# A change to a kernel

A Trainium2 kernel in raw Bass. Each change is traced through the code before it is run; then its result is given, and at the end why.

## The inputs

From the reference program:

~~~python
kernel_name = 'mk_seq_preln_d1_jaxref_r4_557a3c'
_drawn_inputs = setup_inputs
def setup_inputs(seed: int=0):
    np.random.seed(seed)
    _w = jnp.asarray
    def _L0_attn_setup():
        import jax, jax.numpy as jnp
        import numpy as np
        EMBED_DIM = 256
        N_HEADS = 16
        HEAD_DIM = EMBED_DIM // N_HEADS
        MAX_REL = 128
        B, S = (4, 256)
        key = jax.random.key(seed)
        ks = jax.random.split(key, 10)
        sc = 1.0 / np.sqrt(EMBED_DIM)
        return {'q': jax.random.normal(ks[0], (B, S, EMBED_DIM), jnp.float32), 'Wq': jax.random.normal(ks[1], (EMBED_DIM, EMBED_DIM), jnp.float32) * sc, 'bq': jax.random.normal(ks[2], (EMBED_DIM,), jnp.float32) * 0.02, 'Wk': jax.random.normal(ks[3], (EMBED_DIM, EMBED_DIM), jnp.float32) * sc, 'bk': jax.random.normal(ks[4], (EMBED_DIM,), jnp.float32) * 0.02, 'Wv': jax.random.normal(ks[5], (EMBED_DIM, EMBED_DIM), jnp.float32) * sc, 'bv': jax.random.normal(ks[6], (EMBED_DIM,), jnp.float32) * 0.02, 'Wo': jax.random.normal(ks[7], (EMBED_DIM, EMBED_DIM), jnp.float32) * sc, 'bo': jax.random.normal(ks[8], (EMBED_DIM,), jnp.float32) * 0.02, 'rel_table': jax.random.normal(ks[9], (2 * MAX_REL + 1, HEAD_DIM), jnp.float32) * 0.02}
    _L0_attn_in = _L0_attn_setup()
    def _L0_ffn_setup():
        import jax, jax.numpy as jnp
        import numpy as np
        E, H, I = (8, 256, 1024)
        B, S = (4, 512)
        key = jax.random.key(seed)
        k0, k1, k2, k3 = jax.random.split(key, 4)
        s = 0.02
        return {'hidden_states': jax.random.normal(k0, (B, S, H), dtype=jnp.float32), 'w1': jax.random.normal(k1, (E, H, I), dtype=jnp.float32) * s, 'b1': jnp.zeros((E, I), dtype=jnp.float32), 'w2': jax.random.normal(k2, (E, I, H), dtype=jnp.float32) * s, 'b2': jnp.zeros((E, H), dtype=jnp.float32), 'wr': jax.random.normal(k3, (H, E), dtype=jnp.float32) * s, 'br': jnp.zeros((E,), dtype=jnp.float32)}
    _L0_ffn_in = _L0_ffn_setup()
    _d = {'L0_attn_q': _L0_attn_in['q'], 'L0_attn_Wq': _L0_attn_in['Wq'], 'L0_attn_bq': _L0_attn_in['bq'], 'L0_attn_Wk': _L0_attn_in['Wk'], 'L0_attn_bk': _L0_attn_in['bk'], 'L0_attn_Wv': _L0_attn_in['Wv'], 'L0_attn_bv': _L0_attn_in['bv'], 'L0_attn_Wo': _L0_attn_in['Wo'], 'L0_attn_bo': _L0_attn_in['bo'], 'L0_attn_rel_table': _L0_attn_in['rel_table'], 'L0_ffn_w1': _L0_ffn_in['w1'], 'L0_ffn_b1': _L0_ffn_in['b1'], 'L0_ffn_w2': _L0_ffn_in['w2'], 'L0_ffn_b2': _L0_ffn_in['b2'], 'L0_ffn_wr': _L0_ffn_in['wr'], 'L0_ffn_br': _L0_ffn_in['br']}
    _x0 = _d['L0_attn_q']
    _d['L0_attn_q'] = jax.random.normal(jax.random.fold_in(jax.random.key(seed), 1), (2, 2048, 256), dtype=_x0.dtype)
    del _x0
    return _d
def setup_inputs(seed=0):
    import zlib
    import numpy as np
    out = dict(_drawn_inputs(seed))
    spreads = {'L0_ffn_b1': (0.0, 0.409), 'L0_ffn_b2': (0.0, 0.1), 'L0_ffn_br': (0.0, 0.1)}
    factors = {'L0_attn_bq': 24.828, 'L0_attn_bk': 64.0, 'L0_attn_rel_table': 8.0}
    for name, (base, spread) in spreads.items():
        noise = np.random.default_rng([zlib.crc32(name.encode()), seed]).standard_normal(out[name].shape)
        drawn = base * np.exp(spread * noise) if base else spread * noise
        out[name] = jnp.asarray(drawn.astype(out[name].dtype))
    for name, factor in factors.items():
        out[name] = (out[name] * factor).astype(out[name].dtype)
    return out
~~~

## The kernel

This version passes the check below. Parts that the changes do not touch are left out, as marked.

~~~python
import concourse.bass as bass
from concourse import mybir
from contextlib import ExitStack
fp32 = mybir.dt.float32
bf16 = mybir.dt.bfloat16
fp16 = mybir.dt.float16
i32 = mybir.dt.int32
u32 = mybir.dt.uint32
ALU = mybir.AluOpType
ACT = mybir.ActivationFunctionType
AX = mybir.AxisListType
ds = bass.ds
P = 128
B, S, E = 2, 2048, 256
H, D = 16, 16
MAXREL = 128
NREL = 2 * MAXREL + 1
N = B * S
NT = N // P
ST = S // P
BH = B * H
NE, FI = 8, 1024
EPS = 1e-5
Q_PARTS = ("h", "m", "l", "h", "m", "h")
K_PARTS = ("h", "h", "h", "m", "m", "l")
PR = len(Q_PARTS) * D
R_LEFT, R_MAX, R_RIGHT = PR, PR + 3, PR + 5
QR = PR + 8
EXT = S // 4 - 1
VC = 32
EC = 4 * P
NC_ = N // EC
SLOT_TILES = NT + NE - 1
SLOTS = (SLOT_TILES + 1) * P
def sem_wait(eng, sem, value):
    if isinstance(value, int) and value <= 0:
        return
    eng.wait_ge(sem, value)
def wait_apart(eng, sem, value, tick):
    sem_wait(eng, sem, value)
    eng.sem_inc(tick, 1)
def rounds(eng, n, body):
    body(0)
    if n > 1:
        with eng.Fori(1, n) as i:
            body(i)
def project(nc, io, hbm):
    with ExitStack() as ctx:
        sb = lambda n, s, d=fp32: ctx.enter_context(nc.sbuf_tensor(n, s, d))
        sem = lambda n: ctx.enter_context(nc.semaphore(n))
# ... lines 51 to 65 left out
        v = sb("p_v", [P, 2, H, 4, VC])
        relt = sb("p_relt", [D, NREL])
        rele = sb("p_rele", [D, EXT + 1])
        relz = sb("p_relz", [D, P])
# ... lines 70 to 73 left out
        pt = ctx.enter_context(nc.psum_tensor("p_pt", [P, 2, EC], fp32))
        pq = ctx.enter_context(nc.psum_tensor("p_pq", [P, 2, EC], fp32))
        pk = ctx.enter_context(nc.psum_tensor("p_pk", [P, 2, EC], fp32))
        pv = ctx.enter_context(nc.psum_tensor("p_pv", [P, 4, E], fp32))
# ... lines 78 to 91 left out
        STORES = 2 * 6 * 2 + 1
        with nc.Block() as block:
            @block.sync
            def _(sp):
                def load(k, c):
                    sp.dma_start(x[:, k], x_h[:, ds(c, 1)].rearrange("p c t e -> p (c t) e")).then_inc(x_in[k], 16)
# ... lines 98 to 105 left out
                def stores(i):
                    for k in range(2):
                        c = 2 * i + k
                        for n, split, rows in (("q", q_split, Q_PARTS), ("k", k_split, K_PARTS)):
                            for w, need in (("h", 1), ("m", 3), ("l", 4)):
                                sp.wait_ge(split, 4 * c + need)
                                for r, which in enumerate(rows):
                                    if which == w:
# ... lines 114 to 119 left out
                def loads(i):
                    for k in range(2):
                        sp.wait_ge(xn_done, 8 * i + 4 * k + 4)
                        load(k, 2 * i + k + 2)
# ... lines 124 to 132 left out
            def _(pool):
# ... lines 134 to 169 left out
                for r, w in enumerate(K_PARTS):
                    pool.dma_start(hbm["rel"][D * r:D * r + D, :], relp[w][:]).then_inc(rel_stored, 16)
                pool.wait_ge(rel_stored, 16 * len(K_PARTS))
                pool.wait_ge(flags_stored, 16 * (QR - PR + SLOTS // (8 * P)))
            @block.scalar
            def _(act):
                act.wait_ge(weights_in, 96)
                act.activation(bk4[:], bk[:], ACT.Copy, scale=D ** -0.5).then_inc(bk4_done, 1)
                act.wait_ge(bk4_done, 1)
                act.wait_ge(eps_done, 1)
                def chunk(i):
                    for k in range(2):
# ... lines 182 to 184 left out
                        act.wait_ge(turned, c + 1)
                        act.activation(xt[:, k], pt[:], ACT.Copy).then_inc(xt_done, 1)
                        act.wait_ge(q_done, c + 1)
                        sem_wait(act, q_split, i * 8 + 4 * k - 4)
# ... lines 189 to 222 left out
            def _(dve):
                dve.memset(eps[:], EPS).then_inc(eps_done, 1)
                dve.memset(relz[:], 0.0).then_inc(rel_done, 1)
                def norm(k, c):
# ... lines 227 to 236 left out
                    for t in range(4):
                        dve.tensor_scalar(xn[:, k, t], x[:, k, t], mv[:, k, t, 0:1], rs[:, k, t:t + 1],
                                          ALU.subtract, ALU.mult).then_inc(xn_done, 1)
                def split(k, i):
                    c = 2 * i + k
                    f, r = full["q"][:, k], rest["q"]
# ... lines 243 to 259 left out
                edge = MAXREL - 1
                dve.tensor_copy(rele[:, edge:edge + NREL], relt[:]).then_inc(rel_done, 1)
                dve.tensor_scalar(rele[:, 0:edge], relz[:, 0:edge], relt[:, 0:1], None, ALU.add).then_inc(rel_done, 1)
                dve.tensor_scalar(rele[:, edge + NREL:EXT + 1], relz[:, 0:EXT + 1 - edge - NREL],
                                  relt[:, NREL - 1:NREL], None, ALU.add).then_inc(rel_done, 1)
                dve.wait_ge(rel_done, 4)
                dve.tensor_copy(relp["h"][:], rele[:]).then_inc(rel_done, 1)
# ... lines 267 to 274 left out
                def chunk(i):
                    for k in range(2):
                        norm(k, 2 * i + k)
                    for k in range(2):
                        split(k, i)
                rounds(dve, NC_ // 2, chunk)
def scratch(nc):
    def dram(name, shape, dt):
        return nc.dram_tensor(name, shape, dt, kind="Internal").ap()
    return {
        "q": dram("q_stack", [H, QR, N], bf16),
        "k": dram("k_stack", [H, QR, N], bf16),
        "v": dram("v_blocks", [H, P, NT, VC], fp32),
        "rel": dram("rel_stack", [PR, EXT + 1], bf16),
        "x1": dram("x_attended", [N, E], fp32),
        "xn": dram("x_normal", [N, E], fp32),
# ... lines 291 to 293 left out
def far(nc, hbm, ctxn):
    with ExitStack() as ctx:
        sb = lambda n, s, d=fp32: ctx.enter_context(nc.sbuf_tensor(n, s, d))
        sem = lambda n: ctx.enter_context(nc.semaphore(n))
        def row_units(j):
            tiles = [i for i in range(ST) if abs(i - j) > 1]
            n = len(tiles)
            cuts = [round(x * n / 4) for x in range(5)]
            return [tiles[a:b] for a, b in zip(cuts, cuts[1:])]
        def runs(tiles, brk):
            out = []
            for at, i in enumerate(tiles):
                if out and out[-1][0] + out[-1][1] == i and not brk(i):
                    out[-1] = (out[-1][0], out[-1][1] + 1, out[-1][2])
                else:
                    out.append((i, 1, at))
            return out
        ROWT = ST - 2
        NU = 4 * ST
        ident = sb("f_ident", [P, P])
        rel = sb("f_rel", [PR, EXT + 1], bf16)
        q = sb("f_q", [QR, B, S], bf16)
        kl = sb("f_kl", [QR, B, S], bf16)
        kr = sb("f_kr", [QR, B, S], bf16)
        v = sb("f_v", [P, B, ST, VC])
        mq, mk = sb("f_mq", [PR, B, S], bf16), sb("f_mk", [PR, B, S], bf16)
        pb = [sb(f"f_p{i}", [P, ROWT * P]) for i in range(2)]
        os = sb("f_os", [P, 4, P])
        top, top_all, top_rel = sb("f_top", [P, B, 4, ST]), sb("f_top_all", [P, B, ST]), sb("f_top_rel", [P, B, ST])
        terms = sb("f_terms", [P, B, 3, ST])
        GR = 3 * ST
        rest = sb("f_rest", [GR, P])
        part = {w: sb(f"f_t{w}", [GR, B, P], bf16) for w in "hml"}
        sc = [ctx.enter_context(nc.psum_tensor(f"f_sc{i}", [P, 4 * P], fp32)) for i in range(2)]
        m = [ctx.enter_context(nc.psum_tensor(f"f_m{i}", [P, 512], fp32)) for i in range(4)]
        o = ctx.enter_context(nc.psum_tensor("f_o", [P, 4, P], fp32))
        ot = ctx.enter_context(nc.psum_tensor("f_ot", [P, 4, P], fp32))
        ident_done, ones_done, rel_in = sem("f_ident_done"), sem("f_ones_done"), sem("f_rel_in")
        stacks_in, guards_in, m_in, stored = ([sem(f"f_{n}{k}") for k in range(B)] for n in ("in", "guards_in", "m_in", "stored"))
        scored, exps, summed, os_done, turned, ctx_done = (sem(f"f_{n}") for n in ("scored", "exps", "summed", "os_d", "turned", "ctx_d"))
        tick_pe, tick_sp = sem("f_tick_pe"), sem("f_tick_sp")
        to_take, taken, guard_done, guard_turned, split = (
            sem(f"f_{n}") for n in ("to_take", "taken", "guard_d", "guard_turned", "split_d"))
        steps = [st for j in range(ST) for st in [("keys", j, x) for x in range(4)] + [("rel", j, 0)]]
        step_of = {st: i for i, st in enumerate(steps)}
        STEPS = len(steps)
        RING = 4
        reads_before = lambda i: i + sum(kind == "rel" for kind, *_ in steps[:i])
        READS = reads_before(STEPS)
        def heads(body):
            def passes(eng):
                body(None, 0, 0, None)
                body(None, 1, 1, 0)
                for k in range(B):
                    body(k, k, k + 2, k + 1)
                with eng.Fori(1, H - 1) as h:
                    for k in range(B):
                        body(2 * h + k, k, 2 * h + k + 2, 2 * h + k + 1)
                body(BH - 2, 0, None, BH - 1)
                body(BH - 1, 1, None, None)
            return passes
        def rounds_of(pair, k):
            return pair // 2 + 1 if isinstance(pair, int) else (pair - k) // 2 + 1
        with nc.Block() as block:
            @block.sync
            def _(sp):
                flat = lambda ap: ap.rearrange("r h t -> r (h t)")
                at = lambda n, rows, h, k: flat(hbm[n].rearrange("h r t -> r h t")[rows, ds(h, 1), k * S:(k + 1) * S])
                def load_m(h, k):
                    sp.dma_start(mq[:, k], at("q", slice(0, PR), h, k)).then_inc(m_in[k], 16)
                    sp.dma_start(mk[:, k], at("k", slice(0, PR), h, k)).then_inc(m_in[k], 16)
                def load_far(h, k):
                    sp.dma_start(kl[0:PR, k], at("k", slice(0, PR), h, k)).then_inc(stacks_in[k], 16)
                    sp.dma_start(kr[0:PR, k], at("k", slice(0, PR), h, k)).then_inc(stacks_in[k], 16)
                    sp.dma_start(q[0:PR, k], at("q", slice(0, PR), h, k)).then_inc(stacks_in[k], 16)
                    sp.dma_start(v[:, k], hbm["v"].rearrange("h p t c -> p h t c")[:, ds(h, 1), k * ST:(k + 1) * ST]
                                 .rearrange("p h t c -> p (h t) c")).then_inc(stacks_in[k], 16)
                def guards(h, k, pair):
                    wait_apart(sp, split, 4 * pair + 4, tick_sp)
                    for a, row, parts in ((0, R_LEFT, "hml"), (1, R_MAX, "hm"), (2, R_RIGHT, "hml")):
                        for y, w in enumerate(parts):
                            to = hbm["q"][ds(h, 1), row + y, k * S:(k + 1) * S].rearrange("h (t x) -> (h t) x", x=P)
                            sp.dma_start(to, part[w][a * ST:(a + 1) * ST, k]).then_inc(stored[k], 16)
                    wait_apart(sp, stored[k], 16 * GUARD_DMAS * (h + 1), tick_sp)
                    sp.dma_start(q[PR:QR, k], at("q", slice(PR, QR), h, k)).then_inc(guards_in[k], 16)
                GUARD_DMAS = 8
                sp.dma_start(rel[:], hbm["rel"]).then_inc(rel_in, 16)
                load_m(0, 0)
                load_m(0, 1)
                load_far(0, 0)
                sp.wait_ge(to_take, STEPS)
                load_m(1, 0)
                guards(0, 0, 0)
                def during(h, k, m_next=True, far_next=True):
                    n = 2 * h + k
                    nk, nh = 1 - k, h + k
                    if m_next:
                        wait_apart(sp, to_take, STEPS * (n + 2), tick_sp)
                        load_m(nh + 1, nk)
                    if far_next:
                        wait_apart(sp, summed, ST * n, tick_sp)
                        load_far(nh, nk)
                        guards(nh, nk, n + 1)
# ... lines 397 to 407 left out
            def _(pool):
                make_ident(pool, ident, ident_done)
            @block.tensor
            def _(pe):
# ... lines 412 to 414 left out
                def scores(n, k, j, x):
                    u = 4 * j + x
                    sem_wait(pe, exps, NU * n + u - 1)
                    for i, w, place in runs(row_units(j)[x], lambda i: False):
                        side = kl if j < i else kr
                        mm = pe.matmul(sc[u % 2][:, place * P:(place + w) * P], side[:, k, j * P:(j + 1) * P],
                                       q[:, k, i * P:(i + w) * P], start=True, stop=True)
                    mm.then_inc(scored, 1)
                def products(n, k, j):
                    pe.wait_ge(exps, NU * n + 4 * j + 4)
                    if j == 0:
                        sem_wait(pe, os_done, n)
                    for i, w, place in runs([i for i in range(ST) if abs(i - j) > 1], lambda i: i % 4 == 0):
                        g, c = i // 4, i % 4
                        mm = pe.matmul(o[32 * g:32 * g + 32, c:c + w], v[:, k, j], pb[j % 2][:, place * P:(place + w) * P],
                                       start=j == 0, stop=True, skip_group_check=True)
                    mm.then_inc(summed, 1)
                def turn(n):
                    pe.wait_ge(os_done, n + 1)
                    if not isinstance(n, int) or n < BH - 1:
                        sem_wait(pe, split, 4 * (n + 1) + 2)
                    sem_wait(pe, ctx_done, n)
                    for c in range(4):
                        mm = pe.transpose(ot[:, c], os[:, c], ident[:])
                    mm.then_inc(turned, 1)
                def turn_guards(g, k, n):
                    if n is not None:
                        sem_wait(pe, ctx_done, n)
                    wait_apart(pe, guard_done, 2 * g + 2, tick_pe)
                    pe.transpose(ot[0:GR, 0], terms[:, k].rearrange("p a t -> p (a t)"), ident[:])\
                        .then_inc(guard_turned, 1)
                def step(g, k, st):
                    i = step_of[st]
                    kind, t, quarter = st
                    sem_wait(pe, taken, READS * (g - 1) + reads_before(i - RING + 1 + STEPS) if i < RING else READS * g + reads_before(i - RING + 1))
                    if kind == "keys":
                        mm = pe.matmul(m[i % RING][:], mq[:, k, t * P:(t + 1) * P], mk[:, k, quarter * 512:(quarter + 1) * 512], start=True, stop=True)
                    else:
                        mm = pe.matmul(m[i % RING][:, 0:NREL], mq[:, k, t * P:(t + 1) * P],
                                       rel[:, MAXREL - 1:MAXREL - 1 + NREL], start=True, stop=True)
                    mm.then_inc(to_take, 1)
                def body(n, k, g, gs):
                    if n is not None:
                        pe.wait_ge(stacks_in[k], 64 * rounds_of(n, k))
                        pe.wait_ge(guards_in[k], 16 * rounds_of(n, k))
                    if g is not None:
                        pe.wait_ge(m_in[k], 32 * rounds_of(g, k))
                    for j in range(ST):
                        def keys_steps(*quarters):
                            if g is not None:
                                for x in quarters:
                                    step(g, k, ("keys", j, x))
                        if n is not None:
                            scores(n, k, j, 0)
                            if j == 1 and not (isinstance(n, int) and n == 0):
                                turn(n - 1)
                            if j == 4 and gs is not None:
                                turn_guards(gs, 1 - k, n)
                        elif j == 4 and gs is not None:
                            turn_guards(gs, 1 - k, n)
                        keys_steps(0, 1)
                        if n is not None:
                            scores(n, k, j, 1)
                            if j:
                                products(n, k, j - 1)
                            elif not (isinstance(n, int) and n == 0):
                                products(n - 1, 1 - k, ST - 1)
                            scores(n, k, j, 2)
                        keys_steps(2, 3)
                        if n is not None:
                            scores(n, k, j, 3)
                        if g is not None:
                            step(g, k, ("rel", j, 0))
                heads(body)(pe)
                products(BH - 1, 1, ST - 1)
                turn(BH - 1)
            @block.scalar
            def _(act):
                def copy_sums(n):
                    act.wait_ge(summed, ST * n + ST)
                    sem_wait(act, turned, n)
                    act.activation(os[:], o[:], ACT.Copy).then_inc(os_done, 1)
                def body(n, k, g, gs):
                    for j in range(ST):
                        if n is not None:
                            sem_wait(act, summed, ST * n + j - 1)
                        at = 0
                        for x in range(4):
                            if n is not None:
                                u = 4 * j + x
                                w = len(row_units(j)[x]) * P
                                act.wait_ge(scored, NU * n + u + 1)
                                act.activation(pb[j % 2][:, at:at + w], sc[u % 2][:, 0:w], ACT.Exp).then_inc(exps, 1)
                                at += w
                        if j == 0 and n is not None and not (isinstance(n, int) and n == 0):
                            copy_sums(n - 1)
                heads(body)(act)
                copy_sums(BH - 1)
            @block.vector
            def _(dve):
                dve.memset(kl[PR:QR], 0.0).then_inc(ones_done, 1)
                dve.memset(kr[PR:QR], 1.0).then_inc(ones_done, 1)
                dve.wait_ge(ones_done, 2)
                dve.memset(kl[PR:R_RIGHT], 1.0).then_inc(ones_done, 1)
                dve.memset(kr[PR:R_MAX], 0.0).then_inc(ones_done, 1)
                def step(g, k, st):
                    i = step_of[st]
                    kind, t, quarter = st
                    dve.wait_ge(to_take, STEPS * g + i + 1)
                    if kind == "keys":
                        dve.tensor_reduce(top[:, k, quarter, t:t + 1], m[i % RING][:], AX.X, ALU.max).then_inc(taken, 1)
                    else:
                        dve.tensor_reduce(top_rel[:, k, t:t + 1], m[i % RING][:, 0:NREL], AX.X, ALU.max).then_inc(taken, 1)
                        dve.tensor_copy(terms[:, k, 0:3:2, t], m[i % RING][:, 0:NREL:NREL - 1]).then_inc(taken, 1)
                def guard(g, k, stage):
                    if stage == 0:
                        dve.wait_ge(taken, READS * g + READS)
                        dve.tensor_reduce(top_all[:, k], top[:, k].rearrange("p q t -> p t q"), AX.X, ALU.max).then_inc(guard_done, 1)
                    else:
                        dve.wait_ge(guard_done, 2 * g + 1)
                        dve.scalar_tensor_tensor(out=terms[:, k, 1], in0=top_all[:, k], scalar=-1.0, in1=top_rel[:, k],
                                                 op0=ALU.mult, op1=ALU.subtract).then_inc(guard_done, 1)
                def split_guard(g, k, stage):
                    h, mid, low = (part[w][:, k] for w in "hml")
                    if stage == 0:
                        dve.wait_ge(guard_turned, g + 1)
                        sem_wait(dve, stored[k], 128 * (rounds_of(g, k) - 1))
                        dve.tensor_copy(h, ot[0:GR, 0]).then_inc(split, 1)
                        return
                    dve.wait_ge(split, 4 * g + stage)
                    if stage == 1:
                        dve.tensor_tensor(rest[:], ot[0:GR, 0], h, ALU.subtract).then_inc(split, 1)
                    elif stage == 2:
                        dve.tensor_copy(mid, rest[:]).then_inc(split, 1)
                    else:
                        dve.tensor_tensor(low, rest[:], mid, ALU.subtract).then_inc(split, 1)
                def sums(h, k, n):
                    dve.wait_ge(turned, n + 1)
                    c = ctxn[:, ds(h, 1), k].rearrange("p h (g c) x -> p (h g) c x", c=4)
                    dve.tensor_copy(c, ot[:].rearrange("p c (g x) -> p g c x", g=4)[:, :, :, 0:D + 1]).then_inc(ctx_done, 1)
                def body(n, k, g, gs):
                    if g is not None:
                        sem_wait(dve, guard_turned, g - 1)
                    for j in range(ST):
                        if g is not None:
                            for x in range(4):
                                step(g, k, ("keys", j, x))
                                if x == 1 and j == 0 and gs is not None:
                                    guard(gs, 1 - k, 0)
                            step(g, k, ("rel", j, 0))
                        elif j == 0 and gs is not None:
                            guard(gs, 1 - k, 0)
                        if j == 0 and gs is not None:
                            guard(gs, 1 - k, 1)
                        if j == 2 and n is not None and not (isinstance(n, int) and n == 0):
                            prev = (n - 1) // 2 if isinstance(n, int) else ((n - k) // 2 if k else (n - 2) // 2)
                            sums(prev, 1 - k, n - 1)
                        if gs is not None and 5 <= j <= 8:
                            split_guard(gs, 1 - k, j - 5)
                heads(body)(dve)
                sums(H - 1, 1, BH - 1)
                dve.wait_ge(ctx_done, BH)
def near(nc, hbm, ctxn):
    with ExitStack() as ctx:
        sb = lambda n, s, d=fp32: ctx.enter_context(nc.sbuf_tensor(n, s, d))
        sem = lambda n: ctx.enter_context(nc.semaphore(n))
        ident = sb("n_ident", [P, P])
        rel = sb("n_rel", [PR, EXT + 1], bf16)
        kw = [sb(f"n_k{i}", [QR, H, B, 3 * P], bf16) for i in range(2)]
        qw = [sb(f"n_q{i}", [QR, H, B, P], bf16) for i in range(2)]
        vw = [sb(f"n_v{i}", [P, H, B, 3, VC]) for i in range(2)]
        HALF = P // 2
        HB, QB = BH // 2, HALF // 2
        pb = [sb(f"n_p{i}", [P, 2, 2, 2, HB, QB]) for i in range(2)]
        G = BH // 4
        os = sb("n_os", [P, G, P])
        sc = ctx.enter_context(nc.psum_tensor("n_sc", [P, 2, 2, HB, QB], fp32))
        o = ctx.enter_context(nc.psum_tensor("n_o", [P, G, P], fp32))
        ot = ctx.enter_context(nc.psum_tensor("n_ot", [P, G, P], fp32))
# ... lines 594 to 596 left out
        DMAS = 6
        SLOTS_OF = lambda edge: (1, 2) if edge == 0 else (0, 1) if edge == 1 else (0, 1, 2)
        first_step = lambda I: 0 if isinstance(I, int) and I == 0 else 3 * I - 1
        first_pb = lambda buf, edge: 1 if edge is None and buf == 0 else 0
        def tiles(eng, body):
            body(0, 0, 0)
            with eng.Fori(0, ST // 2 - 1) as i:
                for j in range(2):
                    body(2 * i + 1 + j, (1 + j) % 2, None)
            body(ST - 1, 1, 1)
        with nc.Block() as block:
            @block.sync
            def _(sp):
                def load(I, buf, edge):
                    lo = 1 if edge == 0 else 0
                    w = 2 if edge in (0, 1) else 3
                    t0 = I - 1 + lo
                    for b in range(B):
                        sp.dma_start(kw[buf][:, :, b, lo * P:(lo + w) * P],
                                     hbm["k"].rearrange("h r t -> r h t")[:, :, ds(t0 * P + b * S, w * P)]).then_inc(tile_in[buf], 16)
                        sp.dma_start(qw[buf][:, :, b],
                                     hbm["q"].rearrange("h r t -> r h t")[:, :, ds(I * P + b * S, P)]).then_inc(tile_in[buf], 16)
                        sp.dma_start(vw[buf][:, :, b, lo:lo + w],
                                     hbm["v"].rearrange("h p t c -> p h t c")[:, :, ds(t0 + b * ST, w)]).then_inc(tile_in[buf], 16)
                sp.dma_start(rel[:], hbm["rel"]).then_inc(rel_in, 16)
                load(0, 0, 0)
                load(1, 1, None)
                def next_load(I, buf, edge):
                    sp.wait_ge(summed, first_step(I - 1))
                    load(I, buf, edge)
# ... lines 627 to 632 left out
            def _(pool):
                pool.memset(ident[:], 0.0).then_inc(ident_done, 1)
                pool.wait_ge(ident_done, 1)
                pool.affine_select(out=ident[:], in_=ident[:], compare_op=ALU.not_equal, fill=1.0, base=0,
                                   pattern=[[-1, P]], channel_multiplier=1).then_inc(ident_done, 1)
            @block.tensor
            def _(pe):
                pe.wait_ge(ident_done, 2)
                pe.wait_ge(rel_in, 16)
                def scores(buf, s, slot, u):
                    kb, qb = kw[buf], qw[buf]
                    for half in range(2):
# ... lines 645 to 652 left out
                        for i in range(HALF):
                            col = (slot - 1) * P - (s * HALF + i) + 2 * MAXREL - 1
                            mm = pe.matmul(sc[:, half, i // QB, :, i % QB], rel[:, col:col + P],
                                           qb[0:PR, hs, :, s * HALF + i].rearrange("r h b -> r (h b)"),
                                           start=False, stop=True, skip_group_check=True)
                        mm.then_inc(scored, 1)
                def products(I, buf, slot, n, which, step):
                    pe.wait_ge(exps, 4 * step + 4)
                    if n == 0:
                        sem_wait(pe, os_done, I)
                    for g in range(G):
                        for x in range(4):
                            bh = 4 * g + x
                            mm = pe.matmul(o[32 * x:32 * x + 32, g], vw[buf][:, bh // B, bh % B, slot],
                                           pb[which][:, bh // HB, :, :, bh % HB, :].rearrange("p s y q -> p (s y) q"),
                                           start=(n == 0 and g % 4 == 0), stop=True, skip_group_check=True)
                    mm.then_inc(summed, 1)
                def turn(I):
                    sem_wait(pe, os_done, I + 1)
                    sem_wait(pe, ctx_done, I)
                    for g in range(G):
                        mm = pe.transpose(ot[:, g], os[:, g], ident[:])
                    mm.then_inc(turned, 1)
                def tile(I, buf, edge):
                    pe.wait_ge(tile_in[buf], 16 * DMAS if isinstance(I, int) and I < 2 else (I - buf) * (8 * DMAS) + 16 * DMAS)
                    slots, step, p0 = SLOTS_OF(edge), first_step(I), first_pb(buf, edge)
                    for n, slot in enumerate(slots):
                        scores(buf, 0, slot, 2 * (step + n))
                        if n:
                            products(I, buf, slots[n - 1], n - 1, (p0 + n - 1) % 2, step + n - 1)
                        elif edge != 0:
                            products(I - 1, 1 - buf, 2, 2, (p0 + 1) % 2, step - 1)
                        if n == 1 and edge != 0:
                            turn(I - 1)
                        scores(buf, 1, slot, 2 * (step + n) + 1)
# ... lines 688 to 691 left out
            def _(act):
                def tile(I, buf, edge):
                    p0 = first_pb(buf, edge)
                    for n in range(len(SLOTS_OF(edge))):
                        step = first_step(I) + n
                        sem_wait(act, summed, step - 1)
                        for s in range(2):
                            for half in range(2):
                                act.wait_ge(scored, 4 * step + 2 * s + half + 1)
                                act.activation(pb[(p0 + n) % 2][:, half, s], sc[:, half], ACT.Exp).then_inc(exps, 1)
                tiles(act, tile)
            @block.vector
            def _(dve):
                def tile(I, buf, edge):
                    dve.wait_ge(summed, first_step(I) + len(SLOTS_OF(edge)))
                    sem_wait(dve, turned, I)
                    dve.tensor_copy(os[:], o[:]).then_inc(os_done, 1)
                    dve.wait_ge(turned, I + 1)
                    c = ctxn[:, :, :, ds(I, 1), :].rearrange("p h b t c -> p (h b t) c")
                    dve.tensor_tensor(c, ot[:].rearrange("p g (x c) -> p (g x) c", c=VC)[:, :, 0:D + 1], c, ALU.add).then_inc(ctx_done, 1)
                tiles(dve, tile)
                dve.wait_ge(ctx_done, ST)
WS = 64.0
def make_ident(pool, ident, done):
    pool.memset(ident[:], 0.0).then_inc(done, 1)
    pool.wait_ge(done, 1)
    pool.affine_select(out=ident[:], in_=ident[:], compare_op=ALU.not_equal, fill=1.0, base=0,
                       pattern=[[-1, P]], channel_multiplier=1).then_inc(done, 1)
def combine(nc, io, hbm, ctxn, w1, w2, logits):
    with ExitStack() as ctx:
        sb = lambda n, s, d=fp32: ctx.enter_context(nc.sbuf_tensor(n, s, d))
        sem = lambda n: ctx.enter_context(nc.semaphore(n))
# ... lines 724 to 736 left out
        ps = lambda n, s: ctx.enter_context(nc.psum_tensor(n, s, fp32))
# ... lines 738 to 746 left out
        tick_sp = sem("c_tick_sp")
        count = lambda i, b: B * i + b + 1
        def stages(tile, weights=None, load=None):
            def passes(eng):
                def both(e, first=False):
                    if load and not first:
                        load(e)
                    for k in range(2):
                        i = 2 * e + k
                        tile(i, True, not isinstance(i, int) or i >= 1, not isinstance(i, int) or i >= 2)
                        if weights:
                            weights(e, k)
                both(0, True)
                both(1)
                with eng.Fori(2, NE) as e:
                    both(e)
                tile(ST, False, True, True)
                tile(ST + 1, False, False, True)
            return passes
        x_h = io["L0_attn_q"].rearrange("b (t p) e -> p b t e", p=P)
        with nc.Block() as block:
            @block.sync
            def _(sp):
# ... lines 770 to 773 left out
                def load(i):
                    for b in range(B):
                        if not isinstance(i, int):
                            wait_apart(sp, done["xb"], count(i - 1, b), tick_sp)
                        sp.dma_start(x[:, b], x_h[:, b, ds(i, 1)].rearrange("p t e -> p (t e)")).then_inc(x_in[b], 16)
                def stores(i):
                    for b in range(B):
                        sp.wait_ge(done["x1"], count(i, b))
                        sp.dma_start(hbm["x1"].rearrange("(b t p) e -> p b t e", p=P, b=B)[:, b, ds(i, 1)].rearrange("p t e -> p (t e)"),
                                     x1[:, b]).then_inc(stored[b], 16)
                        sp.wait_ge(done["xn"], count(i, b))
                        sp.dma_start(hbm["xn"].rearrange("(b t p) e -> p b t e", p=P, b=B)[:, b, ds(i, 1)].rearrange("p t e -> p (t e)"),
                                     xn[:, b]).then_inc(stored[b], 16)
# ... lines 787 to 794 left out
            def _(pool):
                make_ident(pool, ident, ident_done)
                pool.wait_ge(ident_done, 2)
                pool.wait_ge(consts_in, 64)
                def tile(i):
                    for b in range(B):
                        pool.wait_ge(x_in[b], 16 * i + 16)
                        sem_wait(pool, done["x1"], B * i + b - 1 if not isinstance(i, int) else 0)
                        pool.tensor_tensor(xb[:, b], x[:, b], bo[:], ALU.add).then_inc(done["xb"], 1)
                rounds(pool, ST, tile)
            @block.scalar
            def _(act):
                act.wait_ge(eps_done, 1)
                def load(e, k):
                    act.dma_start(raw[0][:].rearrange("p (c n) -> p c n", c=2) if k == 0 else raw[1][:].rearrange("p (c n) -> p c n", c=8),
                                  io["L0_ffn_w1" if k == 0 else "L0_ffn_w2"][ds(e, 1)].rearrange("a (c p) n -> p (a c) n", p=P))\
                       .then_inc(raw_in[k], 16)
                for k in range(2):
                    load(0, k)
                def tile(i, stage_a, stage_b, stage_c):
                    for b in range(B) if stage_c else ():
                        act.wait_ge(done["xnp"], count(i - 2, b))
                        sem_wait(act, done["lp"], count(i - 3, b))
                        act.activation(xnt[:, b], pn[b][:], ACT.Copy).then_inc(done["xnt"], 1)
                    for b in range(B) if stage_b else ():
                        act.wait_ge(done["mv"], count(i - 1, b))
                        sem_wait(act, done["rs"], count(i - 2, b))
                        act.activation(sd[:, b:b + 1], mv[:, b, 1:2], ACT.Sqrt, bias=eps[:]).then_inc(done["sd"], 1)
                    for b in range(B) if stage_a else ():
                        act.wait_ge(done["ctp"], count(i, b))
                        sem_wait(act, done["o"], count(i - 1, b))
                        act.activation(ct[:, b], pc[b][:], ACT.Copy).then_inc(done["ct"], 1)
                def weights(e, k):
                    act.wait_ge(raw_in[k], 16 * e + 16)
                    w = (w1, w2)[k][0]
                    act.activation(w[:, ds(e, 1)].rearrange("p a n -> p (a n)"), raw[k][:], ACT.Copy, scale=WS).then_inc(hi_done, 1)
                def next_load(e):
                    for k in range(2):
                        act.wait_ge(lo_done, 2 * e - 1 + k)
                        load(e, k)
# ... lines 835 to 903 left out
                def weights(e, k):
                    hi, lo = (w1, w2)[k]
                    dve.wait_ge(hi_done, 2 * e + k + 1)
                    dve.scalar_tensor_tensor(out=lo[:, ds(e, 1)].rearrange("p a n -> p (a n)"), in0=raw[k][:], scalar=WS,
                                             in1=hi[:, ds(e, 1)].rearrange("p a n -> p (a n)"), op0=ALU.mult, op1=ALU.subtract)\
                       .then_inc(lo_done, 1)
# ... lines 910 to 912 left out
def route(nc, io, hbm, logits, gate, slot, owner):
    with ExitStack() as ctx:
        sb = lambda n, s, d=fp32: ctx.enter_context(nc.sbuf_tensor(n, s, d))
        sem = lambda n: ctx.enter_context(nc.semaphore(n))
# ... lines 917 to 929 left out
        pp = ctx.enter_context(nc.psum_tensor("r_pp", [P, NT * NE], fp32))
        pt = ctx.enter_context(nc.psum_tensor("r_pt", [P, NT * NE], fp32))
# ... lines 932 to 935 left out
            def _(sp):
                sp.dma_start(xn[:], hbm["xn"].rearrange("(t p) e -> p t e", p=P)).then_inc(xn_in, 16)
                sp.wait_ge(xn_in, 16)
# ... lines 939 to 956 left out
            def _(act):
                act.wait_ge(gap_done, 1)
                act.activation(ex[:], gap[:], ACT.Exp).then_inc(ex_done, 1)
            @block.tensor
            def _(pe):
                pe.wait_ge(below_done, 1)
                pe.wait_ge(oh_done, 1)
                flat = ohb[:].rearrange("p t e -> p (t e)")
                pe.matmul(pp[:], below[:], flat, start=True, stop=True).then_inc(ranked, 1)
                pe.matmul(pt[:], ones[:], flat, start=True, stop=True).then_inc(ranked, 1)
# ... lines 967 to 969 left out
                def then(ins):
                    n[0] += 1
                    ins.then_inc(step, 1)
                    dve.wait_ge(step, n[0])
# ... lines 974 to 1012 left out
def experts(nc, io, hbm, w1, w2, owner):
    with ExitStack() as ctx:
        sb = lambda n, s, d=fp32: ctx.enter_context(nc.sbuf_tensor(n, s, d))
        sem = lambda n: ctx.enter_context(nc.semaphore(n))
        (w1h, w1l), (w2h, w2l) = w1, w2
        KC, IC = E // P, FI // P
        HC = IC // 2
# ... lines 1020 to 1027 left out
        px = [ctx.enter_context(nc.psum_tensor(f"e_px{k}", [P, KC, P], fp32)) for k in range(2)]
        ph = [ctx.enter_context(nc.psum_tensor(f"e_ph{k}", [P, IC, P], fp32)) for k in range(2)]
        py = [ctx.enter_context(nc.psum_tensor(f"e_py{k}", [P, E], fp32)) for k in range(2)]
# ... lines 1031 to 1038 left out
        def tile_pairs(eng, body):
            body(0, True)
            with eng.Fori(1, T2 - 1) as i:
                body(i, True)
            body(T2 - 1, False)
        with nc.Block() as block:
# ... lines 1045 to 1048 left out
                def load(t, k):
                    sp.dma_start(xs[:, k], xs_h[:, ds(t, 1)].rearrange("p t e -> p (t e)")).then_inc(x_in[k], 16)
                def store(t, k):
                    sp.wait_ge(ys_done, t + 1)
                    sp.dma_start(y_h[:, ds(t, 1)].rearrange("p t e -> p (t e)"), ys[:, k]).then_inc(stored[k], 16)
# ... lines 1054 to 1066 left out
            def _(pool):
                make_ident(pool, ident, ident_done)
# ... lines 1069 to 1074 left out
                def turn(i, k):
                    t = 2 * i + k
                    pe.wait_ge(x_in[k], 16 * i + 16)
                    sem_wait(pe, xl_done, t - 1)
                    for c in range(KC):
                        mm = pe.transpose(px[k][:, c], xs[:, k, c * P:(c + 1) * P], ident[:])
                    mm.then_inc(xt_done, 1)
                def up(i, k, e):
                    t = 2 * i + k
                    pe.wait_ge(xl_done, t + 1)
                    sem_wait(pe, g_done, IC * (t - 1))
                    for n in range(IC):
                        terms = [(w, x, c) for w, x in ((w1h, xh), (w1h, xl), (w1l, xh)) for c in range(KC)]
                        for m, (w, x, c) in enumerate(terms):
                            mm = pe.matmul(ph[k][:, n], w[:, ds(e, 1), c * FI + n * P:c * FI + (n + 1) * P].rearrange("p a n -> p (a n)"),
                                           x[:, k, c], start=m == 0, stop=m == len(terms) - 1)
                        if n % HC == HC - 1:
                            mm.then_inc(h_done, 1)
                def down(i, k, e):
                    t = 2 * i + k
                    pe.wait_ge(gl_done, t + 1)
                    sem_wait(pe, ys_done, t - 1)
                    terms = [(x, w, n) for n in range(IC) for x, w in ((gh, w2h), (gl, w2h), (gh, w2l))]
                    for m, (x, w, n) in enumerate(terms):
                        mm = pe.matmul(py[k][:], x[:, k, n], w[:, ds(e, 1), n * E:(n + 1) * E].rearrange("p a n -> p (a n)"),
                                       start=m == 0, stop=m == len(terms) - 1)
                    mm.then_inc(y_done, 1)
                def tiles(i, more):
                    e = [pe.value_load(owner[0:1, ds(2 * i + k, 1)], min_val=0, max_val=NE - 1) for k in range(2)]
                    for k in range(2):
                        up(i, k, e[k])
                    for k in range(2) if more else ():
                        turn(i + 1, k)
                    for k in range(2):
                        down(i, k, e[k])
# ... lines 1110 to 1113 left out
            def _(act):
                act.wait_ge(b1_turned, 1)
                act.activation(b1[:], px[0][:, 0, 0:NE * IC], ACT.Copy).then_inc(b1_done, 1)
                act.wait_ge(b1_done, 1)
                def high(i, k):
                    t = 2 * i + k
                    act.wait_ge(xt_done, t + 1)
                    sem_wait(act, h_done, 2 * (t - 1))
                    act.activation(xh[:, k], px[k][:], ACT.Copy).then_inc(xh_done, 1)
                def tiles(i, more):
                    e = [act.value_load(owner[0:1, ds(2 * i + k, 1)], min_val=0, max_val=NE - 1) for k in range(2)]
                    for k in range(2):
                        t = 2 * i + k
                        sem_wait(act, gl_done, t - 1)
                        for n in range(IC):
                            if n % HC == 0:
                                act.wait_ge(h_done, 2 * t + n // HC + 1)
                            act.activation(g[:, k, n], ph[k][:, n], ACT.Gelu, bias=b1[:, ds(e[k] * IC + n, 1)], scale=1.0 / WS)\
                               .then_inc(g_done, 1)
                    for k in range(2) if more else ():
                        high(i + 1, k)
# ... lines 1135 to 1139 left out
                def low(i, k):
                    dve.wait_ge(xh_done, 2 * i + k + 1)
                    dve.tensor_tensor(xl[:, k], px[k][:], xh[:, k], ALU.subtract).then_inc(xl_done, 1)
# ... lines 1143 to 1164 left out
def gather(nc, hbm, out, gate, slot):
    with ExitStack() as ctx:
        sb = lambda n, s, d=fp32: ctx.enter_context(nc.sbuf_tensor(n, s, d))
        sem = lambda n: ctx.enter_context(nc.semaphore(n))
        CH = 8
# ... lines 1170 to 1175 left out
            def _(pool):
                for t in range(NT):
                    pool.indirect_dma_start(out=y[:, t], out_offset=None, in_=hbm["y"],
                                            in_offset=bass.IndirectOffsetOnAxis(ap=slot[:, t:t + 1], axis=0),
                                            bounds_check=SLOTS - 1, oob_is_err=True).then_inc(y_in[t // CH], 16)
            @block.vector
            def _(dve):
                dve.wait_ge(x_in, 16)
                for t in range(NT):
                    dve.wait_ge(y_in[t // CH], 16 * CH)
                    dve.scalar_tensor_tensor(out=x1[:, t], in0=y[:, t], scalar=gate[:, t:t + 1], in1=x1[:, t], op0=ALU.mult, op1=ALU.add)\
                       .then_inc(done, 1)
            @block.sync
            def _(sp):
                sp.dma_start(x1[:], hbm["x1"].rearrange("(t p) e -> p t e", p=P)).then_inc(x_in, 16)
                for c in range(NT // CH):
                    sp.wait_ge(done, CH * (c + 1))
                    sp.dma_start(out_h[:, c * CH:(c + 1) * CH], x1[:, c * CH:(c + 1) * CH]).then_inc(stored, 16)
                sp.wait_ge(stored, 16 * (NT // CH))
def build(nc, io, out):
    hbm = scratch(nc)
    project(nc, io, hbm)
    with ExitStack() as ctx:
        sb = lambda n, s, d=fp32: ctx.enter_context(nc.sbuf_tensor(n, s, d))
        logits = sb("logits", [P, B, ST, NE])
        gate, slot, owner = sb("gate", [P, NT]), sb("slot", [P, NT], u32), sb("owner", [P, SLOT_TILES + 1], i32)
        with ExitStack() as attention:
            ctxn = attention.enter_context(nc.sbuf_tensor("ctxn", [P, H, B, ST, D + 1], fp32, side="right"))
# ... lines 1204 to 1211 left out
def kernel(**inputs):
# ... lines 1213 to 1217 left out
    for name, value in inputs.items():
        a = np.ascontiguousarray(value)
        arrays[f"in_{name}"] = a
        io[name] = nc.dram_tensor(f"in_{name}", a.shape, mybir.dt.from_np(a.dtype), kind="ExternalInput").ap()
    out = nc.dram_tensor("out", (B, S, E), fp32, kind="ExternalOutput").ap()
# ... lines 1223 to 1226 left out
~~~

## The check

Each version is built for the chip and then run in the instruction-level simulator with its race detector on. The run must end, and the outputs must be finite and agree with the reference within bounds. A version can fail by a data race, a semaphore race, a deadlock, NaN or inf, wrong values, a read of memory that it has not written, or a refusal by the build. The simulator fills memory that was never written with NaN and refuses most reads of bytes that still belong to an earlier tile.

## Change 1, to the kernel above

~~~diff
--- before.py
+++ after.py
@@ -332,14 +332,13 @@
         stacks_in, guards_in, m_in, stored = ([sem(f"f_{n}{k}") for k in range(B)] for n in ("in", "guards_in", "m_in", "stored"))
         scored, exps, summed, os_done, turned, ctx_done = (sem(f"f_{n}") for n in ("scored", "exps", "summed", "os_d", "turned", "ctx_d"))
         tick_pe, tick_sp = sem("f_tick_pe"), sem("f_tick_sp")
-        to_take, taken, guard_done, guard_turned, split = (
-            sem(f"f_{n}") for n in ("to_take", "taken", "guard_d", "guard_turned", "split_d"))
+        to_take, taken, ends_done, guard_done, guard_turned, split = (
+            sem(f"f_{n}") for n in ("to_take", "taken", "ends_d", "guard_d", "guard_turned", "split_d"))
         steps = [st for j in range(ST) for st in [("keys", j, x) for x in range(4)] + [("rel", j, 0)]]
         step_of = {st: i for i, st in enumerate(steps)}
         STEPS = len(steps)
         RING = 4
-        reads_before = lambda i: i + sum(kind == "rel" for kind, *_ in steps[:i])
-        READS = reads_before(STEPS)
+        rels_before = lambda i: sum(kind == "rel" for kind, *_ in steps[:i])
         def heads(body):
             def passes(eng):
                 body(None, 0, 0, None)
@@ -440,13 +439,16 @@
                 def turn_guards(g, k, n):
                     if n is not None:
                         sem_wait(pe, ctx_done, n)
+                    pe.wait_ge(ends_done, ST * g + ST)
                     wait_apart(pe, guard_done, 2 * g + 2, tick_pe)
                     pe.transpose(ot[0:GR, 0], terms[:, k].rearrange("p a t -> p (a t)"), ident[:])\
                         .then_inc(guard_turned, 1)
                 def step(g, k, st):
                     i = step_of[st]
                     kind, t, quarter = st
-                    sem_wait(pe, taken, READS * (g - 1) + reads_before(i - RING + 1 + STEPS) if i < RING else READS * g + reads_before(i - RING + 1))
+                    sem_wait(pe, taken, STEPS * g + i - RING + 1)
+                    if steps[i - RING][0] == "rel":
+                        sem_wait(pe, ends_done, ST * g if i < RING else ST * g + rels_before(i - RING + 1))
                     if kind == "keys":
                         mm = pe.matmul(m[i % RING][:], mq[:, k, t * P:(t + 1) * P], mk[:, k, quarter * 512:(quarter + 1) * 512], start=True, stop=True)
                     else:
@@ -495,6 +497,8 @@
                     sem_wait(act, turned, n)
                     act.activation(os[:], o[:], ACT.Copy).then_inc(os_done, 1)
                 def body(n, k, g, gs):
+                    if g is not None:
+                        sem_wait(act, guard_turned, g - 1)
                     for j in range(ST):
                         if n is not None:
                             sem_wait(act, summed, ST * n + j - 1)
@@ -506,6 +510,10 @@
                                 act.wait_ge(scored, NU * n + u + 1)
                                 act.activation(pb[j % 2][:, at:at + w], sc[u % 2][:, 0:w], ACT.Exp).then_inc(exps, 1)
                                 at += w
+                        if g is not None:
+                            act.wait_ge(taken, STEPS * g + step_of["rel", j, 0] + 1)
+                            act.activation(terms[:, k, 0:3:2, j], m[step_of["rel", j, 0] % RING][:, 0:NREL:NREL - 1], ACT.Copy)\
+                               .then_inc(ends_done, 1)
                         if j == 0 and n is not None and not (isinstance(n, int) and n == 0):
                             copy_sums(n - 1)
                 heads(body)(act)
@@ -525,10 +533,9 @@
                         dve.tensor_reduce(top[:, k, quarter, t:t + 1], m[i % RING][:], AX.X, ALU.max).then_inc(taken, 1)
                     else:
                         dve.tensor_reduce(top_rel[:, k, t:t + 1], m[i % RING][:, 0:NREL], AX.X, ALU.max).then_inc(taken, 1)
-                        dve.tensor_copy(terms[:, k, 0:3:2, t], m[i % RING][:, 0:NREL:NREL - 1]).then_inc(taken, 1)
                 def guard(g, k, stage):
                     if stage == 0:
-                        dve.wait_ge(taken, READS * g + READS)
+                        dve.wait_ge(taken, STEPS * g + STEPS)
                         dve.tensor_reduce(top_all[:, k], top[:, k].rearrange("p q t -> p t q"), AX.X, ALU.max).then_inc(guard_done, 1)
                     else:
                         dve.wait_ge(guard_done, 2 * g + 1)
~~~

### Trace

1. The diff, hunk by hunk.
- Hunk 1: adds semaphore `ends_done`; replaces `reads_before` and `READS` by `rels_before`.
- Hunk 2: `turn_guards` on TensorE gains `pe.wait_ge(ends_done, ST * g + ST)`; `step` waits on `taken` at `STEPS * g + i - RING + 1`, and on `ends_done` when the slot's previous user was a "rel" step. Touches PSUM `m[0..3]` and `terms`.
- Hunk 3: ScalarE `body` gains `sem_wait(act, guard_turned, g - 1)`.
- Hunk 4: ScalarE waits on `taken`, copies `m[..][:, 0:NREL:NREL - 1]` into `terms[:, k, 0:3:2, j]`, increments `ends_done`.
- Hunk 5: VectorE loses that copy and its `taken` increment; `guard` stage 0 waits at `STEPS * g + STEPS`.

2. Counts. `ST` = 16, `STEPS` = 80, `RING` = 4; the rel step of row j has i = 5j+4. `taken` now rises once per step, from VectorE only, 80 per g. `ends_done` rises once per row, from ScalarE only, 16 per g. The g values run 0, 1, then 2, 3, then 2h+k+2 for h = 1..14, that is 4..31: 32 rounds in order on every engine.

3. Does TensorE overwrite a slot that VectorE is still reducing? 80 is a multiple of 4, so global step 80g+i reuses the slot of step 80g+i-4, whose reduce is increment 80g+i-3. The wait is `STEPS * g + i - RING + 1` = 80g+i-3. For g=0, i=0..3 it is -3..0 and is skipped; i=4 waits for 1. For g=1, i=0 it is 77, the reduce of step 76. For g=31, i=79 it is 2556 of 2560. The counts match.

4. Does TensorE overwrite a slot that ScalarE is still copying? For i ≥ 4, `steps[i - RING]` is rel when i-4 = 5j+4, so i = 8, 13, ..., 78. For i=8, `rels_before(5)` = 1, the copy of row 0. For i=78, `rels_before(75)` = 15, the copy of row 14 (step 74, slot 2; 78 % 4 = 2). For i < 4 the index is negative: i=3 gives `steps[-1]`, the rel step 79, slot 3, and the wait is `ST * g`, all 16 copies of round g-1. With g=0 it is 0 and skipped. Every rel slot is covered.

5. Bank collision on `m`. The Trainium skill, PSUM — Partial Sum Buffer, states that a ScalarE read and a VectorE read of one bank and quadrant at once collide. Each `m[i]` is [128, 512] fp32, 2 KiB per partition, one bank. ScalarE waits `act.wait_ge(taken, STEPS * g + step_of["rel", j, 0] + 1)`: for j=0, g=0 that is 5, the completion of the reduce of step 4, which itself followed `dve.wait_ge(to_take, STEPS * g + i + 1)`. So the matmul and the reduce are both complete before the copy. VectorE's next read of that slot follows matmul i+4, which follows `ends_done` by step 4. The three accesses form a chain.

6. Operand legality. The source is a PSUM fp32 read of columns 0 and 256 (`NREL` = 257), both written by `m[i % RING][:, 0:NREL]`. The destination is SBUF fp32, rows a = 0 and 2, element j, a step of 32 elements. ScalarE reads PSUM, and `ACT.Copy` takes no bias operand. Two elements go in and two come out, at 4-byte aligned addresses.

7. `terms[:, k]`, writer to reader. The transpose in `turn_guards(gs, 1 - k, n)` reads all three rows for round gs. Rows 0 and 2 were formerly covered through `taken` and `guard_done`; that cover left with the removed copy. The new `pe.wait_ge(ends_done, ST * g + ST)` asks for 16 at gs=0 and 512 at gs=31, the last total. Row 1 stays under `guard_done` at 2g+2. An instruction `wait_apart` follows with its own wait and tick increment, so both waits precede the transpose.

8. `terms[:, k]`, reader to next writer. Round g rewrites the half that round g-2 transposed. That transpose is increment g-1 of `guard_turned`, and ScalarE waits `sem_wait(act, guard_turned, g - 1)`. For g=2 it waits for 1, the turn of round 0, issued in `body(None, 1, 1, 0)`. For g=0 and 1 it is skipped and the halves are fresh. VectorE's write of `terms[:, k, 1]` for round gs comes after its own wait on `guard_turned` at gs, or gs-1 in the previous body for gs=31, and touches bytes 64..127 of the half, apart from ScalarE's rows.

9. Neighbours on ScalarE. Before the copy stands the Exp from `sc` into `pb`; after it `copy_sums` (`o` into `os`) or the next Exp. Successive copies write different j. None of these neighbours shares bytes with another, so no same-engine wait is needed between them.

10. Deadlock: can the new waits close a cycle? ScalarE order per row is exp(j,0..3), then copy(j), then `copy_sums` at j=0. TensorE order per row is scores(j,0), keys 0 and 1, scores(j,1), products(j-1), scores(j,2), keys 2 and 3, scores(j,3), rel(j).
- copy(j) needs the reduce of rel(j), which needs TensorE to reach the end of row j. TensorE's waits in row j: scores u needs exps up to u-2, products(j-1) needs exp(j-1,3), and step 5j+3 (keys 3) needs copy(j-1). All lie before copy(j) on ScalarE. Exp(j,0) needs `summed` at 16n+j-1, products(j-2), issued in row j-1.
- `turn(n - 1)` at j=1 needs `os_done` n, from `copy_sums(n - 1)`, now behind copy(0). That copy needs only row 0 of TensorE and VectorE. `copy_sums` needs products(n-1, 15), issued in row 0.
- VectorE in row 0 runs `guard(gs, 1 - k, 0)` after x=1, waiting for `taken` at 80gs+80 = 80g, already passed by its own reduces. `guard(gs, 1 - k, 1)` comes after the rel reduce.
- `sums` at VectorE j=2 needs `turned`, from row 1; it delays only the reduces of row 3 on, and TensorE's `ctx_done` wait at j=4 is met.
- `turn_guards` at j=4 needs the copies of round gs = g-1, all from the previous body. ScalarE's wait on `guard_turned` likewise refers to the previous body.
- In the last bodies g is None: `body(BH - 2, 0, None, BH - 1)` waits for `ends_done` 512, delivered in the body before.
Each wait points backward in this joint order.

11. Semaphore races and register values. `taken` and `ends_done` each have one producing engine, and the Trainium skill, PSUM — Partial Sum Buffer, gives the ScalarE and VectorE queues as strict FIFO. Inside `Fori`, g ≥ 4, so the smallest new values are 317, 64 and 3, all positive. `load_m` still waits on `to_take`, whose count is unchanged at 80 per round. Lines 397 to 407 and 412 to 414 are left out; whether they name `READS` cannot be seen, and the diff shows no hunk there. How many waits the builder lets stand before one instruction is not printed either.

12. Values. The copy moves the same two fp32 columns to the same places as the removed VectorE copy, so the guard rows keep their meaning.

13. Weighing. No race, cycle or illegal operand appears in the printed lines. The riskiest new access is ScalarE's read of the rel bank of `m`, closed in front by `act.wait_ge(taken, STEPS * g + step_of["rel", j, 0] + 1)` and behind by the `ends_done` wait in `step`. The version should pass.

Verdict before the run: it passes the check (chance of passing: 88 in 100).

### Result

The version passed the check.

## Why change 1 passed

A near version failed with a data race:

~~~text
PsumBankConflict: PSUM bank conflict (core 0): Activation READ(f_m0) and the earlier DVE READ(f_m0) both use PSUM bank 2, partitions 0-31, and nothing orders them: the earlier instruction is DVE instruction #186 and engine Activation is only synchronized with DVE instructions through #182.
Prior Instruction I-5944 : DVE TensorReduce wait:S[f_to_take]>=5 out=[dt.float32@f_top_rel_set:[[32, 128], [1, 1]]] in=[dt.float32@f_m0_set:[[512, 128], [1, 257]]] op=AluOpType.max axis=AxisListType.X  update:S[f_taken]++1
[cut]
~~~

From that version to this one:

~~~diff
--- before.py
+++ after.py
@@ -512,5 +512,5 @@
                                 at += w
                         if g is not None:
-                            act.wait_ge(to_take, STEPS * g + step_of["rel", j, 0] + 1)
+                            act.wait_ge(taken, STEPS * g + step_of["rel", j, 0] + 1)
                             act.activation(terms[:, k, 0:3:2, j], m[step_of["rel", j, 0] % RING][:, 0:NREL:NREL - 1], ACT.Copy)\
                                .then_inc(ends_done, 1)
~~~

The change gives each "rel" slot of `m` a second reader on another engine: ScalarE copies `m[step_of["rel", j, 0] % RING][:, 0:NREL:NREL - 1]` and VectorE reduces `m[i % RING][:, 0:NREL]`. In the kernel before the change both reads were VectorE's, so no second reading engine touched the bank.

The deciding rule, from the Trainium skill, PSUM — Partial Sum Buffer: two engines on one bank and quadrant at once collide, read against read included. The message applies the same rule.

The line that holds it is `act.wait_ge(taken, STEPS * g + step_of["rel", j, 0] + 1)`. For g=0, j=0 the rel step is 4, its slot 4 % 4 = 0, the value 5: the completion of that slot's reduce, which itself waited for the matmul.

The near version waited on `to_take` at the same value, which only says the matmul finished. The reduce waits on that same count, so nothing put the copy after it. Its message shows that pair: `f_m0`, the `TensorReduce` I-5944 with `wait:S[f_to_take]>=5` over 257 columns, and Activation synchronized with DVE only through #182, while the reduce is #186.

Behind the copy, the `ends_done` wait in `step` holds back the next matmul into the slot, and `pe.wait_ge(ends_done, ST * g + ST)` holds back the transpose of `terms`; no run of a version without these is shown. Neither version's behaviour on a chip is shown.

The trace in hindsight. Step 5 decided it: it named the read-against-read bank collision and closed it with the wait on `taken` at 5, the line whose replacement by `to_take` gives the near version's message. Step 11 rested on left-out lines (397 to 407, 412 to 414) and on unprinted builder behaviour; the pass settles that no left-out line still needs `READS` and that the build accepts the added waits. It also settles, for the simulator only, step 6 (ScalarE's strided PSUM copy builds and gives agreeing values) and step 10 (the run ends).

To carry over. When one of two reads of a PSUM bank and quadrant moves from VectorE to ScalarE, check that one of the two reads is ordered after the other's completion, not only after the matmul's, and that the next matmul into that bank and quadrant is ordered after both readers.
